# Graph attention layer with layer norm, masked softmax, ELU and residual

A Trainium2 kernel in raw Bass, and a series of changes to it. Each change is traced through the code, then its result is given.

The kernel normalises the rows of `x`, transposes them in `G` groups on the tensor engine, applies a ReLU as they leave PSUM, and forms the scores `s1` and `s2` and the products with `W`. The exponential of the leaky score splits into a positive and a negative factor, so attention becomes matmuls of two fp8 masks, built from `adj` and score signs, against scaled rows that `uv` keeps as fp16 high and low parts. The first two node blocks are summed while `uv` is still being filled; a hardware loop then handles the remaining pairs of blocks. The sync, GpSimd, scalar, vector and tensor engines each run their own list, ordered against one another only by semaphore counts. Much memory is shared: `x_sb`, `hn_t_low` and the `early` scratch lie inside `uv`, and the score and mean results use the `acc_plus` and `acc_minus` banks before the attention sums do.

## The inputs

The reference program's inputs, by name, type and shape:

~~~text
x: float32 [8192, 128]
adj: int32 [8192, 8192]
L0_gnn_W: float32 [128, 128]
L0_gnn_a: float32 [256, 1]
~~~

## The kernel

This version passes the check below.

~~~python
import concourse.bass as bass
from concourse import mybir
from contextlib import ExitStack
dt = mybir.dt
ALU = mybir.AluOpType
ACT = mybir.ActivationFunctionType
AX = mybir.AxisListType
RMAX = bass.bass_isa.ReduceOp.max
ALPHA = 0.2
EPS = 1e-5
PLUS, MINUS = 0x20, 0x10
NOEDGE = PLUS | MINUS
PLUS4, MINUS4 = PLUS * 0x01010101, MINUS * 0x01010101
MINUS_RESCALE = 4.0
FP16_TOP = 32768.0
def build(nc, x, adj, W, a, out):
    N, F = x.shape
    P = 128
    NB = N // P
    NQ = 4
    QC = N // NQ
    NH = 2
    CC = QC // NH
    NS = 4
    NT = CC // 128
    NK = 4
    NJ = NH * NT * NK
    NI = NB // 2
    CH = 2 * NH
    R = F + 1
    CW = CC // 4
    G = NJ // NK
    XP = 4
    GP = G // XP
    f32, f16, u32 = dt.float32, dt.float16, dt.uint32
    x_tiles = x.rearrange("(b p) f -> p b f", p=P)
    x_quarters = x.rearrange("(g m p) f -> g p m f", g=NQ, p=P)
    out_tiles = out.rearrange("(b p) f -> p b f", p=P)
    adj_view = adj.rearrange("(b s a) (g h c) -> g h a b s c", s=NS, a=32, g=NQ, h=NH)
    ctx = ExitStack()
    with ctx:
        def sb(name, shape, d):
            return ctx.enter_context(nc.sbuf_tensor(name, shape, d))
        def bank(name):
            return ctx.enter_context(nc.psum_tensor(name, [P, 512], f32))
        def sem(name):
            return ctx.enter_context(nc.semaphore(name))
        raw = sb("raw", [P, CH * NS * CC], dt.int32)
        noedge = sb("noedge", [P, NH, NS * CC], dt.uint8)
        code = sb("code", [P, NH, NS * CC], dt.int8)
        minus = sb("minus", [P, NH, NS * CW], u32)
        plus = sb("plus", [P, NH, NS * CW], u32)
        uv = sb("uv", [P, NJ, 4 * R], f16)
        s2row = sb("s2row", [P, QC], f32)
        s1bias = sb("s1bias", [P, NB, NS], f32)
        a_plus = sb("a_plus", [P, NB], f32)
        a_now = sb("a_now", [P, 2], f32)
        a_minus = sb("a_minus", [P, NB], f32)
        h_bound = sb("h_bound", [P, 1], f32)
        mean_h = sb("mean_h", [P, F], f32)
        scaled_plus = sb("scaled_plus", [P, 2, 2 * R], f32)
        both = sb("both", [P, 2, 2 * R], f32)
        sums = sb("sums", [P, 2, R], f32)
        empty = sb("empty", [P, 2], f32)
        den = sb("den", [P, 2], f32)
        rden = sb("rden", [P, 2], f32)
        rscale = sb("rscale", [P, 2], f32)
        ident = sb("ident", [P, P], f32)
        ones = sb("ones", [P, P], f32)
        w_sb = sb("w_sb", [P, F], f32)
        a_sb = sb("a_sb", [P, 2], f32)
        wa_rep = sb("wa_rep", [P, 2, 32], f32)
        colsum = sb("colsum", [P, G], f32)
        colmean = sb("colmean", [P, 1], f32)
        s1col = sb("s1col", [P, NB], f32)
        small = sb("small", [P, 13], f32)
        hn_t_high = sb("hn_t_high", [P, G // 2, NK * P], f32)
        bexp = sb("bexp", [P, 2, NJ], f32)
        bscaled = sb("bscaled", [P, 2, NJ], f32)
        uv_more = sb("uv_more", [P, 2, NK, F], f32)
        zmax = sb("zmax", [P, 3, NB], f32)
        hn = sb("hn", [P, 4, NQ, F], f32)
        slot_words = NS * CC
        raw_slot = [raw[:, q * slot_words:(q + 1) * slot_words].rearrange("p (s c) -> p s c", s=NS)
                    for q in range(CH)]
        uv_flat = uv[:, :, :].rearrange("p j c -> p (j c)")
        x_sb = uv_flat[:, 0:2 * NB * F].bitcast(f32).rearrange("p (m g f) -> p m g f", g=NQ, f=F)
        low_start = 3 * NJ // 4 * 4 * R
        hn_t_low = uv_flat[:, low_start:low_start + N].bitcast(f32).rearrange("p (m n) -> p m n", n=NK * P)
        hn_t = [hn_t_low[:, m, :] for m in range(G // 2)] + [hn_t_high[:, m, :] for m in range(G // 2)]
        ring2 = [t[:, :, :].rearrange("p i c -> p (i c)")[:, 0:NK * F].rearrange("p (k f) -> p k f", f=F)
                 for t in (scaled_plus, both)]
        uv32 = [[hn[:, 0, :, :], hn[:, 1, :, :]], [hn[:, 2, :, :], hn[:, 3, :, :]], ring2,
                [uv_more[:, w, :, :] for w in range(2)]]
        UVR = len(uv32)
        fallback, y, ymin, yexp, elu1, xres, result = [
            hn[:, i // 2, 2 * (i % 2):2 * (i % 2) + 2, :] for i in range(7)]
        early = uv_flat[:, low_start - N:low_start].bitcast(f32)
        sel = early[:, 0:NQ * P].rearrange("p (g q a) -> p g q a", g=NQ, q=NQ)
        ln = early[:, NQ * P:NQ * P + 8 * NB].rearrange("p (i b) -> p i b", b=NB)
        stats = early[:, NQ * P + 8 * NB:NQ * P + 14 * NB].rearrange("p (b i) -> p b i", i=6)
        s1_turned = early[:, NQ * P + 14 * NB:NQ * P + 22 * NB].rearrange("p (t a) -> p t a", a=32)
        later = NQ * P + 22 * NB
        w_t, w_sq, colmean_rep = [early[:, later + P * i:later + P * (i + 1)] for i in range(3)]
        s2_turned = uv_flat[:, 0:2 * NJ * 32].bitcast(f32).rearrange("p (j a) -> p j a", a=32)
        noedge_words = [noedge[:, h, :].bitcast(u32) for h in range(NH)]
        code_words = [code[:, h, :].bitcast(u32) for h in range(NH)]
        acc_plus = [bank(f"acc_plus{i}") for i in range(2)]
        acc_minus = [bank(f"acc_minus{i}") for i in range(2)]
        work = [bank(f"work{i}") for i in range(4)]
        s2_ps = acc_plus
        s1b_ps = acc_minus[0][:, 0:NS * NB]
        s1_ps = acc_minus[1]
        misc_ps = acc_minus[1]
        mean_ps = acc_minus[1][:, 0:F]
        x_landed = [sem(f"x_landed{i}") for i in range(XP)]
        w_landed = sem("w_landed")
        adj_landed = [sem(f"adj_landed{q}") for q in range(CH)]
        ident_ready = sem("ident_ready")
        ones_ready = sem("ones_ready")
        weights_step = sem("weights_step")
        pe_weights = sem("pe_weights")
        bound_root = sem("bound_root")
        stats_step = sem("stats_step")
        var_ready = sem("var_ready")
        root_ready = sem("root_ready")
        hn_act = sem("hn_act")
        centred = sem("centred")
        hn_pool = sem("hn_pool")
        turned = sem("turned")
        evac_dve = sem("evac_dve")
        evac_act = sem("evac_act")
        s1_mm = sem("s1_mm")
        s1_transposed = sem("s1_transposed")
        s1_spread_mm = sem("s1_spread_mm")
        s1bias_ready = sem("s1bias_ready")
        s1col_ready = sem("s1col_ready")
        minus_one = sem("minus_one")
        s2_mm = sem("s2_mm")
        s2_copied = sem("s2_copied")
        s2_step = sem("s2_step")
        s2max_ready = sem("s2max_ready")
        bexp_ready = sem("bexp_ready")
        aexp_ready = sem("aexp_ready")
        mean_step = sem("mean_step")
        mean_mm = sem("mean_mm")
        rstd_ready = sem("rstd_ready")
        s2_maxima = sem("s2_maxima")
        s2_turned_parts = sem("s2_turned_parts")
        bscaled_ready = sem("bscaled_ready")
        den_ready = sem("den_ready")
        h_mm = sem("h_mm")
        uv32_ready = sem("uv32_ready")
        high_ready = sem("high_ready")
        low_pool = sem("low_pool")
        low_dve = sem("low_dve")
        noedge_dve = sem("noedge_dve")
        noedge_act = sem("noedge_act")
        signs_ready = sem("signs_ready")
        code_ready = sem("code_ready")
        code_turned = sem("code_turned")
        masks_ready = sem("masks_ready")
        chunk_summed = sem("chunk_summed")
        pair_factors = sem("pair_factors")
        plus_scaled = sem("plus_scaled")
        both_added = sem("both_added")
        sums_ready = sem("sums_ready")
        finish_step = sem("finish_step")
        elu_exp = sem("elu_exp")
        xres_landed = sem("xres_landed")
        result_ready = sem("result_ready")
        result_stored = sem("result_stored")
        FINISH_STEPS = 10
        S_ACT = 1
        S_DVE = NS - S_ACT
        block = ctx.enter_context(nc.Block())
        def parity(n, q):
            return q % 2 if isinstance(n, int) and n == 0 else q // NH
        def half(n, q):
            return q // 2 if isinstance(n, int) and n == 0 else q % NH
        def load_adj(eng, n, q, quarters):
            for g in quarters:
                eng.dma_start(raw_slot[q][32 * g:32 * g + 32, :, :],
                              adj_view[g, half(n, q), :, 2 * n + parity(n, q), :, :]).then_inc(adj_landed[q], 16)
        def load_x(eng, i, quarters):
            for g in quarters:
                eng.dma_start(x_sb[:, GP * i:GP * (i + 1), g, :], x_quarters[g, :, GP * i:GP * (i + 1), :])\
                    .then_inc(x_landed[i], 16)
        def by_set(group):
            return group.rearrange("f (k g b) -> f k g b", k=NK, g=NQ)
        def by_node(bank_):
            return bank_[:, :].rearrange("f (g b k) -> f k g b", g=NQ, k=NK)
        def by_quarter(row, i):
            return row.rearrange("p (g t) -> p g t", g=NQ)[:, :, NK * XP * i:NK * XP * (i + 1)]
        def lows_pool(gr):
            return gr + 1 + (gr + 1) // 2
        def lows_dve(gr):
            return gr // 2 + 1
        def low_part(eng, gr, w):
            lo = uv[:, NK * gr:NK * gr + NK, 2 * R * w + R:2 * R * w + R + F]
            hi = uv[:, NK * gr:NK * gr + NK, 2 * R * w:2 * R * w + F]
            return eng.tensor_tensor(lo, uv32[gr % UVR][w], hi, ALU.subtract)
        @block.sync
        def _(sp):
            sp.dma_start(w_sb[:, :], W).then_inc(w_landed, 16)
            for i in range(2):
                sp.dma_start(a_sb[:, i:i + 1], a[i * F:(i + 1) * F, :]).then_inc(w_landed, 16)
            for i in range(XP):
                load_x(sp, i, range(NQ))
            for q in range(CH):
                load_adj(sp, 0, q, range(NQ))
            def load_iteration(n):
                for q in range(CH):
                    sp.wait_ge(noedge_dve, CH * n + q - CH + 1)
                    sp.wait_ge(noedge_act, CH * n + q - CH + 1)
                    load_adj(sp, n, q, (0, 1))
            load_iteration(1)
            sp.wait_ge(low_pool, lows_pool(G - 1))
            sp.wait_ge(low_dve, lows_dve(G - 1))
            sp.dma_start(xres[:, :, :], x_tiles[:, 0:2, :]).then_inc(xres_landed, 16)
            with sp.Fori(2, NI) as n:
                load_iteration(n)
                sp.wait_ge(result_ready, n - 1)
                sp.dma_start(out_tiles[:, bass.ds(2 * n - 4, 2), :], result[:, :, :])\
                    .then_inc(result_stored, 16)
                sp.dma_start(xres[:, :, :], x_tiles[:, bass.ds(2 * n - 2, 2), :]).then_inc(xres_landed, 16)
            sp.wait_ge(result_ready, NI - 1)
            sp.dma_start(out_tiles[:, NB - 4:NB - 2, :], result[:, :, :]).then_inc(result_stored, 16)
            sp.dma_start(xres[:, :, :], x_tiles[:, NB - 2:NB, :]).then_inc(xres_landed, 16)
            sp.wait_ge(result_ready, NI)
            sp.dma_start(out_tiles[:, NB - 2:NB, :], result[:, :, :]).then_inc(result_stored, 16)
            sp.wait_ge(result_stored, 16 * NI)
        @block.gpsimd
        def _(pool):
            pool.memset(ident[:, :], 0.0).then_inc(ident_ready, 1)
            pool.wait_ge(ident_ready, 1)
            pool.affine_select(out=ident[:, :], in_=ident[:, :], compare_op=ALU.not_equal, fill=1.0,
                               base=0, pattern=[[-1, P]], channel_multiplier=1).then_inc(ident_ready, 1)
            pool.wait_ge(ident_ready, 2)
            for g in range(NQ):
                for q in range(NQ):
                    pool.tensor_copy(sel[:, g, q, :], ident[:, 32 * g:32 * g + 32]).then_inc(ident_ready, 1)
            for i in range(XP):
                gr = GP * i + GP - 1
                part = slice(NQ * gr, NQ * gr + NQ)
                def along(row):
                    return ln[:, row, part].rearrange("p (g o) -> p g o", o=1).to_broadcast([P, NQ, F])
                pool.wait_ge(rstd_ready, i + 1)
                if i:
                    pool.wait_ge(turned, gr - 3)
                pool.tensor_tensor(hn[:, gr % 4, :, :], x_sb[:, gr, :, :], along(0), ALU.subtract)\
                    .then_inc(centred, 1)
                pool.wait_ge(centred, i + 1)
                pool.tensor_tensor(hn[:, gr % 4, :, :], hn[:, gr % 4, :, :], along(7), ALU.mult)\
                    .then_inc(hn_pool, 1)
            pool.wait_ge(s2_step, 1)
            pool.partition_all_reduce(small[:, 1:2], small[:, 0:1], P, RMAX).then_inc(s2max_ready, 1)
            for gr in range(G):
                for w in range(1 + gr % 2):
                    pool.wait_ge(high_ready, 2 * gr + w + 1)
                    low_part(pool, gr, w).then_inc(low_pool, 1)
        @block.scalar
        def _(act):
            def edge_bytes(n, q, load=None, first=False):
                c = CH * n + q
                slot = q % 2
                if load is not None:
                    act.wait_ge(noedge_dve, c - 1)
                    act.wait_ge(noedge_act, c - 1)
                    load_adj(act, *load, (2, 3))
                act.wait_ge(adj_landed[q], 64 * n + 64)
                if not first:
                    act.wait_ge(code_turned, c - 1)
                act.activation(noedge[:, slot, S_DVE * CC:].bitcast(dt.int8),
                               raw_slot[q][:, S_DVE:, :].rearrange("p s c -> p (s c)"),
                               ACT.Sign, scale=2.0, bias=small[:, 7:8]).then_inc(noedge_act, 1)
            def signs(n, q, groups):
                h, slot = half(n, q), q % 2
                for s in groups:
                    act.activation(code[:, slot, s * CC:(s + 1) * CC], s2row[:, h * CC:(h + 1) * CC],
                                   ACT.Sign, bias=s1bias_at(n, q, s)).then_inc(signs_ready, 1)
            def chunk(n, q, load=None):
                edge_bytes(n, q, load)
                signs(n, q, range(NS))
            def s1bias_at(n, q, s):
                b = 2 * n + parity(n, q)
                return s1bias[:, bass.ds(b, 1), s:s + 1].rearrange("p b s -> p (b s)")
            def scale_plus(pair, par):
                first = isinstance(pair, int) and pair == 0
                act.wait_ge(chunk_summed, CH * pair + (3 + par if first else NH * par + NH))
                act.wait_ge(pair_factors, pair + 1)
                act.activation(scaled_plus[:, par, :], acc_plus[par][:, 0:2 * R], ACT.Copy,
                               scale=a_now[:, par:par + 1]).then_inc(plus_scaled, 1)
            def fetch_factors(pair):
                act.activation(a_now[:, :], a_plus[:, bass.ds(2 * pair, 2)], ACT.Copy)\
                    .then_inc(pair_factors, 1)
            def elu_exponential(pair):
                act.wait_ge(finish_step, FINISH_STEPS * pair + 8)
                act.activation(yexp[:, :, :], ymin[:, :, :], ACT.Exp).then_inc(elu_exp, 1)
            def root(i):
                part = slice(i * NB // XP, (i + 1) * NB // XP)
                act.wait_ge(var_ready, i + 1)
                act.activation(ln[:, 2, part], ln[:, 1, part], ACT.Sqrt).then_inc(root_ready, 1)
            def normalise(gr):
                act.wait_ge(rstd_ready, gr // GP + 1)
                if gr >= 4:
                    act.wait_ge(turned, gr - 3)
                for g in range(NQ):
                    b = NQ * gr + g
                    ins = act.activation(hn[:, gr % 4, g, :], x_sb[:, gr, g, :], ACT.Identity,
                                         scale=ln[:, 7, b:b + 1], bias=ln[:, 3, b:b + 1])
                ins.then_inc(hn_act, 1)
            def evacuate(gr):
                act.wait_ge(turned, gr + 1)
                act.activation(by_set(hn_t[gr]), by_node(work[gr % 4]), ACT.Relu,
                               accum_out=colsum[:, gr:gr + 1]).then_inc(evac_act, 1)
            def s2_rows(i):
                act.wait_ge(s2_mm, i + 1)
                act.activation(s2row[:, 512 * i:512 * (i + 1)].rearrange("p (m b k) -> p m k b", k=NK, b=32),
                               s2_ps[i % 2][:, :].rearrange("p (m k b) -> p m k b", k=NK, b=32),
                               ACT.Copy).then_inc(s2_copied, 1)
            root(0)
            for gr in range(G):
                if gr % GP != GP - 1:
                    normalise(gr)
                if gr % GP == 1 and gr // GP + 1 < XP:
                    root(gr // GP + 1)
                if gr == 3:
                    act.wait_ge(weights_step, 4)
                    act.activation(small[:, 3:4], small[:, 2:3], ACT.Sqrt, scale=float(F)).then_inc(bound_root, 1)
                if gr >= 2 and gr % 2:
                    evacuate(gr - 2)
                if gr in (9, 13):
                    s2_rows(gr // 4 - 2)
            act.wait_ge(minus_one, 1)
            act.activation(small[:, 12:13], small[:, 7:8], ACT.Exp)
            edge_bytes(0, 0, first=True)
            edge_bytes(0, 1, first=True)
            evacuate(G - 1)
            s2_rows(2)
            s2_rows(3)
            act.wait_ge(s1bias_ready, 1)
            signs(0, 0, range(NS))
            def high_parts(gr):
                for w in range(2):
                    act.wait_ge(uv32_ready, 2 * gr + w + 1)
                    act.activation(uv[:, NK * gr:NK * gr + NK, 2 * R * w:2 * R * w + F],
                                   uv32[gr % UVR][w], ACT.Copy).then_inc(high_ready, 1)
            act.wait_ge(s2_turned_parts, XP)
            act.wait_ge(s2_step, 3)
            act.activation(bexp[:, 0, :], s2_turned[:, :, 0], ACT.Exp, bias=small[:, 4:5]).then_inc(bexp_ready, 1)
            act.activation(bexp[:, 1, :], s2_turned[:, :, 0], ACT.Exp, bias=small[:, 5:6],
                           scale=ALPHA).then_inc(bexp_ready, 1)
            high_parts(0)
            signs(0, 1, (0,))
            high_parts(1)
            signs(0, 1, (1,))
            high_parts(2)
            signs(0, 1, (2,))
            high_parts(3)
            signs(0, 1, (3,))
            high_parts(4)
            edge_bytes(0, 2, load=(1, 0))
            high_parts(5)
            signs(0, 2, (0,))
            high_parts(6)
            signs(0, 2, (1,))
            high_parts(7)
            signs(0, 2, (2, 3))
            high_parts(8)
            edge_bytes(0, 3, load=(1, 1))
            high_parts(9)
            signs(0, 3, (0,))
            high_parts(10)
            signs(0, 3, (1,))
            high_parts(11)
            signs(0, 3, (2, 3))
            high_parts(12)
            edge_bytes(1, 0, load=(1, 2))
            high_parts(13)
            signs(1, 0, (0,))
            high_parts(14)
            signs(1, 0, (1,))
            high_parts(15)
            signs(1, 0, (2, 3))
            act.wait_ge(s2_step, 6)
            act.activation(a_plus[:, :], zmax[:, 1, :], ACT.Exp).then_inc(aexp_ready, 1)
            act.activation(a_minus[:, :], zmax[:, 2, :], ACT.Exp).then_inc(aexp_ready, 1)
            chunk(1, 1, load=(1, 3))
            act.wait_ge(aexp_ready, 1)
            fetch_factors(0)
            scale_plus(0, 0)
            scale_plus(0, 1)
            chunk(1, 2, load=(2, 0))
            chunk(1, 3, load=(2, 1))
            elu_exponential(0)
            def iteration(n, last=False):
                chunk(n, 0, load=(n, 2))
                fetch_factors(n - 1)
                scale_plus(n - 1, 0)
                chunk(n, 1, load=(n, 3))
                chunk(n, 2, load=None if last else (n + 1, 0))
                scale_plus(n - 1, 1)
                chunk(n, 3, load=None if last else (n + 1, 1))
                elu_exponential(n - 1)
            with act.Fori(2, NI - 1) as n:
                iteration(n)
            iteration(NI - 1, last=True)
            act.wait_ge(plus_scaled, NB - 2)
            fetch_factors(NI - 1)
            scale_plus(NI - 1, 0)
            scale_plus(NI - 1, 1)
            elu_exponential(NI - 1)
        @block.vector
        def _(dve):
            dve.memset(ones[:, :], 1.0).then_inc(ones_ready, 1)
            dve.memset(small[:, 7:8], -1.0).then_inc(minus_one, 1)
            step = [0]
            def after(ins):
                step[0] += 1
                ins.then_inc(stats_step, 1)
                dve.wait_ge(stats_step, step[0])
            def variances(i):
                part = slice(i * NB // XP, (i + 1) * NB // XP)
                dve.wait_ge(x_landed[i], 16 * NQ)
                for b in range(i * NB // XP, (i + 1) * NB // XP):
                    ins = dve.bn_stats(stats[:, b, :], x_sb[:, b // NQ, b % NQ, :])
                after(ins)
                mean_e, m2_e = stats[:, part, 1], stats[:, part, 2]
                mean_o, m2_o = stats[:, part, 4], stats[:, part, 5]
                dve.tensor_tensor(ln[:, 3, part], mean_e, mean_o, ALU.add)
                dve.tensor_tensor(ln[:, 4, part], mean_e, mean_o, ALU.subtract)
                after(dve.tensor_tensor(ln[:, 5, part], m2_e, m2_o, ALU.add))
                dve.tensor_scalar(ln[:, 0, part], ln[:, 3, part], 0.5, None, ALU.mult)
                dve.tensor_scalar(ln[:, 5, part], ln[:, 5, part], 1.0 / F, EPS, ALU.mult, ALU.add)
                after(dve.tensor_tensor(ln[:, 6, part], ln[:, 4, part], ln[:, 4, part], ALU.mult))
                dve.scalar_tensor_tensor(ln[:, 1, part], ln[:, 6, part], 0.25, ln[:, 5, part],
                                         ALU.mult, ALU.add).then_inc(var_ready, 1)
            def inverse_roots(i):
                part = slice(i * NB // XP, (i + 1) * NB // XP)
                dve.wait_ge(root_ready, i + 1)
                after(dve.reciprocal(ln[:, 3, part], ln[:, 2, part]))
                after(dve.tensor_tensor(ln[:, 4, part], ln[:, 3, part], ln[:, 3, part], ALU.mult))
                after(dve.tensor_tensor(ln[:, 5, part], ln[:, 4, part], ln[:, 1, part], ALU.mult))
                after(dve.tensor_scalar(ln[:, 6, part], ln[:, 5, part], -0.5, 1.5, ALU.mult, ALU.add))
                after(dve.tensor_tensor(ln[:, 7, part], ln[:, 6, part], ln[:, 3, part], ALU.mult))
                dve.scalar_tensor_tensor(ln[:, 3, part], ln[:, 0, part], -1.0, ln[:, 7, part],
                                         ALU.mult, ALU.mult).then_inc(rstd_ready, 1)
            def evacuate(groups):
                for gr in groups:
                    dve.wait_ge(turned, gr + 1)
                    dve.tensor_scalar(by_set(hn_t[gr]), by_node(work[gr % 4]), 0.0, None, ALU.max, ALU.add,
                                      accum_out=colsum[:, gr:gr + 1]).then_inc(evac_dve, 1)
            def weights():
                dve.wait_ge(w_landed, 48)
                dve.tensor_tensor(w_sq, w_sb[:, :], w_sb[:, :], ALU.mult).then_inc(weights_step, 1)
                dve.wait_ge(pe_weights, 1)
                dve.tensor_copy(w_t, misc_ps[:, 0:F]).then_inc(weights_step, 1)
            def weights_end():
                dve.wait_ge(ones_ready, 1)
                dve.wait_ge(pe_weights, 3)
                for i in range(2):
                    ins = dve.tensor_scalar(wa_rep[:, i, :], ones[:, 0:32], misc_ps[:, 128 + i:129 + i], None,
                                            ALU.mult)
                ins.then_inc(weights_step, 1)
                dve.reduce_max(small[:, 2:3], misc_ps[:, 256:256 + F], AX.X).then_inc(weights_step, 1)
            def bound():
                dve.wait_ge(bound_root, 1)
                dve.tensor_scalar(h_bound[:, :], small[:, 3:4], 1e-30, None, ALU.max).then_inc(weights_step, 1)
                dve.wait_ge(weights_step, 5)
                dve.reciprocal(small[:, 6:7], h_bound[:, :]).then_inc(weights_step, 1)
            def s1_turn(i):
                dve.wait_ge(s1_mm, i + 1)
                if i:
                    dve.wait_ge(s1_spread_mm, i)
                dve.transpose(s1_turned[:, :, :], s1_ps[:, :].rearrange("p (t a) -> p t a", a=32))\
                    .then_inc(s1_transposed, 1)
            def s1_copy(i):
                dve.wait_ge(s1_spread_mm, i + 1)
                dve.tensor_copy(by_quarter(s1bias[:, :, :].rearrange("p b s -> p (b s)"), i),
                                by_quarter(s1b_ps, i)).then_inc(s1bias_ready, 1)
            def s2_largest(i):
                dve.wait_ge(s2_copied, i + 1)
                dve.reduce_max(small[:, 8 + i:9 + i], s2row[:, 512 * i:512 * (i + 1)], AX.X).then_inc(s2_maxima, 1)
            def s2_turn(i):
                if i == 0:
                    dve.wait_ge(hn_act, GP - 1)
                    dve.wait_ge(hn_pool, 1)
                dve.transpose(s2_turned[:, 16 * i:16 * (i + 1), :].rearrange("p (t k) a -> p t k a", k=NK),
                              s2row[:, 512 * i:512 * (i + 1)].rearrange("p (t b k) -> p t k b", b=32, k=NK))\
                    .then_inc(s2_turned_parts, 1)
            def denominators(h):
                sets = slice(NJ // NH * h, NJ // NH * (h + 1))
                for w in range(2):
                    dve.tensor_scalar(uv[:, sets, 2 * R * w + F], bexp[:, w, sets], FP16_TOP, None,
                                      ALU.mult).then_inc(den_ready, 1)
                dve.wait_ge(den_ready, 4 * h + 2)
                for w in range(2):
                    dve.scalar_tensor_tensor(uv[:, sets, 2 * R * w + R + F], bexp[:, w, sets], FP16_TOP,
                                             uv[:, sets, 2 * R * w + F], ALU.mult, ALU.subtract)\
                        .then_inc(den_ready, 1)
            def constants():
                dve.wait_ge(s1bias_ready, XP)
                for s in range(NS):
                    rows = slice(32 * s, 32 * s + 32)
                    ins = dve.tensor_copy(s1col[rows, :], s1bias[rows, :, s])
                ins.then_inc(s1col_ready, 1)
                dve.wait_ge(s1col_ready, 1)
                dve.tensor_scalar(zmax[:, 0, :], s1col[:, :], small[:, 1:2], None, ALU.add).then_inc(s2_step, 1)
                dve.wait_ge(s2_step, 4)
                dve.tensor_scalar(zmax[:, 1, :], zmax[:, 0, :], 1.0 - ALPHA, 0.0, ALU.mult, ALU.min)\
                    .then_inc(s2_step, 1)
                dve.tensor_scalar(zmax[:, 2, :], zmax[:, 0, :], ALPHA - 1.0, 0.0, ALU.mult, ALU.min)\
                    .then_inc(s2_step, 1)
            def edge_bytes(n, q, first=False):
                c = CH * n + q
                slot = q % 2
                dve.wait_ge(adj_landed[q], 64 * n + 64)
                if not first:
                    dve.wait_ge(code_ready, c - 1)
                dve.tensor_scalar(noedge[:, slot, 0:S_DVE * CC],
                                  raw_slot[q][:, 0:S_DVE, :].rearrange("p s c -> p (s c)"),
                                  0.0, float(NOEDGE), ALU.is_le, ALU.mult).then_inc(noedge_dve, 1)
            def codes(n, q):
                c = CH * n + q
                slot = q % 2
                dve.wait_ge(noedge_dve, c + 1)
                dve.wait_ge(noedge_act, c + 1)
                dve.wait_ge(signs_ready, NS * c + NS)
                dve.scalar_tensor_tensor(code_words[slot], code_words[slot], MINUS4, noedge_words[slot],
                                         ALU.bitwise_xor, ALU.bitwise_or).then_inc(code_ready, 1)
            def masks(n, q, first=False):
                c = CH * n + q
                slot = q % 2
                dve.wait_ge(code_ready, c + 1)
                if not first:
                    dve.wait_ge(chunk_summed, c - 1)
                dve.transpose(minus[:, slot, :].rearrange("p (t s a) -> p s t a", s=NS, a=32),
                              code_words[slot].rearrange("p (s t b) -> p s t b", s=NS, b=32))\
                    .then_inc(code_turned, 1)
                dve.wait_ge(code_turned, c + 1)
                dve.tensor_scalar(plus[:, slot, :], minus[:, slot, :], PLUS4, PLUS4,
                                  ALU.bitwise_and, ALU.bitwise_xor).then_inc(masks_ready, 1)
                dve.tensor_scalar(minus[:, slot, :], minus[:, slot, :], MINUS4, MINUS4,
                                  ALU.bitwise_and, ALU.bitwise_xor).then_inc(masks_ready, 1)
            def chunk(n, q):
                edge_bytes(n, q)
                codes(n, q)
                masks(n, q)
            def add_minus(b, par):
                dve.wait_ge(plus_scaled, b + 1)
                dve.scalar_tensor_tensor(both[:, par, :], acc_minus[par][:, 0:2 * R], a_minus[:, bass.ds(b, 1)],
                                         scaled_plus[:, par, :], ALU.mult, ALU.add).then_inc(both_added, 1)
                dve.wait_ge(both_added, b + 1)
                dve.tensor_tensor(sums[:, par, :], both[:, par, 0:R], both[:, par, R:2 * R],
                                  ALU.add).then_inc(sums_ready, 1)
            def finish(pair):
                base = FINISH_STEPS * pair
                dve.wait_ge(sums_ready, 2 * pair + 2)
                dve.tensor_scalar(empty[:, :], sums[:, :, F], 0.0, None, ALU.is_equal).then_inc(finish_step, 1)
                dve.scalar_tensor_tensor(den[:, :], sums[:, :, F], 0.0, sums[:, :, F],
                                         ALU.is_equal, ALU.add).then_inc(finish_step, 1)
                dve.wait_ge(finish_step, base + 2)
                dve.reciprocal(rden[:, :], den[:, :]).then_inc(finish_step, 1)
                dve.wait_ge(finish_step, base + 3)
                dve.tensor_scalar(rscale[:, :], rden[:, :], h_bound[:, :], None, ALU.mult).then_inc(finish_step, 1)
                dve.wait_ge(finish_step, base + 4)
                for par in range(2):
                    dve.tensor_scalar(fallback[:, par, :], mean_h[:, :], empty[:, par:par + 1], None,
                                      ALU.mult).then_inc(finish_step, 1)
                dve.wait_ge(finish_step, base + 6)
                for par in range(2):
                    ins = dve.scalar_tensor_tensor(y[:, par, :], sums[:, par, 0:F], rscale[:, par:par + 1],
                                                   fallback[:, par, :], ALU.mult, ALU.add)
                ins.then_inc(finish_step, 1)
                dve.wait_ge(finish_step, base + 7)
                dve.tensor_scalar(ymin[:, :, :], y[:, :, :], 0.0, None, ALU.min).then_inc(finish_step, 1)
            def finish_elu(pair):
                base = FINISH_STEPS * pair
                dve.wait_ge(elu_exp, pair + 1)
                dve.tensor_scalar(yexp[:, :, :], yexp[:, :, :], -1.0, None, ALU.add).then_inc(finish_step, 1)
                dve.wait_ge(finish_step, base + 9)
                dve.scalar_tensor_tensor(elu1[:, :, :], y[:, :, :], 0.0, yexp[:, :, :],
                                         ALU.max, ALU.add).then_inc(finish_step, 1)
                dve.wait_ge(finish_step, base + 10)
                dve.wait_ge(xres_landed, 16 * pair + 16)
            def put_result(pair, first=False):
                if not first:
                    dve.wait_ge(result_stored, 16 * pair)
                dve.tensor_tensor(result[:, :, :], elu1[:, :, :], xres[:, :, :], ALU.add)\
                    .then_inc(result_ready, 1)
            variances(0)
            inverse_roots(0)
            weights()
            variances(1)
            weights_end()
            evacuate((0,))
            inverse_roots(1)
            bound()
            variances(2)
            evacuate((2,))
            inverse_roots(2)
            evacuate((4,))
            variances(3)
            inverse_roots(3)
            evacuate((6,))
            s1_turn(0)
            edge_bytes(0, 0, first=True)
            evacuate((8,))
            s2_largest(0)
            s2_turn(0)
            s1_copy(0)
            evacuate((10,))
            s1_turn(1)
            s2_largest(1)
            s2_turn(1)
            evacuate((12,))
            s1_copy(1)
            edge_bytes(0, 1, first=True)
            evacuate((14,))
            s1_turn(2)
            s2_largest(2)
            s2_turn(2)
            s2_largest(3)
            dve.wait_ge(s2_maxima, XP)
            dve.reduce_max(small[:, 0:1], small[:, 8:12], AX.X).then_inc(s2_step, 1)
            s2_turn(3)
            dve.wait_ge(s2max_ready, 1)
            dve.tensor_scalar(small[:, 4:5], small[:, 1:2], -1.0, None, ALU.mult).then_inc(s2_step, 1)
            dve.tensor_scalar(small[:, 5:6], small[:, 1:2], -ALPHA, None, ALU.mult).then_inc(s2_step, 1)
            s1_turn(3)
            dve.wait_ge(evac_act, G // 2)
            dve.wait_ge(evac_dve, G // 2)
            dve.reduce_sum(colmean[:, :], colsum[:, :], AX.X).then_inc(mean_step, 1)
            dve.wait_ge(mean_step, 1)
            dve.tensor_scalar(colmean_rep, ones[:, :], colmean[:, :], 1.0 / N,
                              ALU.mult, ALU.mult).then_inc(mean_step, 1)
            s1_copy(2)
            dve.wait_ge(bexp_ready, 2)
            dve.wait_ge(weights_step, 6)
            for w in range(2):
                dve.tensor_scalar(bscaled[:, w, :], bexp[:, w, :], small[:, 6:7], FP16_TOP,
                                  ALU.mult, ALU.mult).then_inc(bscaled_ready, 1)
            dve.wait_ge(bscaled_ready, 2)
            def scaled_factors(gr):
                dve.wait_ge(h_mm, gr + 1)
                if gr >= UVR:
                    dve.wait_ge(low_pool, lows_pool(gr - UVR))
                    if gr % 2 == 0:
                        dve.wait_ge(low_dve, lows_dve(gr - UVR))
                h4 = work[gr % 4][:, :].rearrange("p (k f) -> p k f", k=NK)
                for w in range(2):
                    factor = bscaled[:, w, NK * gr:NK * gr + NK].rearrange("p (k o) -> p k o", o=1)\
                        .to_broadcast([P, NK, F])
                    dve.tensor_tensor(uv32[gr % UVR][w], h4, factor, ALU.mult).then_inc(uv32_ready, 1)
            def low(gr):
                dve.wait_ge(high_ready, 2 * gr + 2)
                low_part(dve, gr, 1).then_inc(low_dve, 1)
            scaled_factors(0)
            denominators(0)
            codes(0, 0)
            low(0)
            s1_copy(3)
            masks(0, 0, first=True)
            scaled_factors(1)
            scaled_factors(2)
            dve.wait_ge(mean_mm, 1)
            dve.tensor_copy(mean_h[:, :], mean_ps).then_inc(mean_step, 1)
            scaled_factors(3)
            low(2)
            scaled_factors(4)
            codes(0, 1)
            masks(0, 1, first=True)
            scaled_factors(5)
            low(4)
            edge_bytes(0, 2)
            scaled_factors(6)
            scaled_factors(7)
            dve.wait_ge(h_mm, G // 2)
            denominators(1)
            low(6)
            constants()
            codes(0, 2)
            scaled_factors(8)
            scaled_factors(9)
            masks(0, 2)
            low(8)
            edge_bytes(0, 3)
            scaled_factors(10)
            scaled_factors(11)
            low(10)
            codes(0, 3)
            scaled_factors(12)
            masks(0, 3)
            low(12)
            scaled_factors(13)
            edge_bytes(1, 0)
            scaled_factors(14)
            scaled_factors(15)
            low(14)
            codes(1, 0)
            masks(1, 0)
            dve.wait_ge(aexp_ready, 2)
            dve.tensor_scalar(a_minus[:, :], a_minus[:, :], MINUS_RESCALE, None, ALU.mult).then_inc(aexp_ready, 1)
            dve.wait_ge(aexp_ready, 3)
            add_minus(0, 0)
            add_minus(1, 1)
            def iteration(n, first=False):
                if not first:
                    chunk(n, 0)
                chunk(n, 1)
                if not first:
                    add_minus(2 * n - 1, 1)
                finish(n - 1)
                chunk(n, 2)
                chunk(n, 3)
                finish_elu(n - 1)
                put_result(n - 1, first=first)
                add_minus(2 * n, 0)
            iteration(1, first=True)
            with dve.Fori(2, NI) as n:
                iteration(n)
            add_minus(NB - 1, 1)
            finish(NI - 1)
            finish_elu(NI - 1)
            put_result(NI - 1)
        @block.tensor
        def _(pe):
            pe.wait_ge(w_landed, 48)
            pe.wait_ge(ident_ready, 2)
            pe.transpose(misc_ps[:, 0:F], w_sb[:, :], ident[:, :]).then_inc(pe_weights, 1)
            pe.wait_ge(weights_step, 2)
            pe.matmul(misc_ps[:, 256:256 + F], ones[:, :], w_sq, start=True, stop=True)\
                .then_inc(pe_weights, 1)
            pe.matmul(misc_ps[:, 128:130], w_t, a_sb[:, :], start=True, stop=True).then_inc(pe_weights, 1)
            def evacuated(upto):
                if upto >= 1:
                    pe.wait_ge(evac_dve, (upto + 1) // 2)
                if upto >= 2:
                    pe.wait_ge(evac_act, upto // 2)
            def scores_along(i):
                evacuated(4 * i + 4)
                if i >= 2:
                    pe.wait_ge(s2_copied, i - 1)
                part = hn_t_low if i < 2 else hn_t_high[:, :, :]
                view = part.rearrange("f m (k g b) -> f g (m k) b", k=NK, g=NQ)
                first = GP * NK * (i % 2)
                for g in range(NQ):
                    ins = pe.matmul(s2_ps[i % 2][32 * g:32 * g + 32, :], wa_rep[:, 1, :],
                                    view[:, g, first:first + GP * NK, :], start=True, stop=True)
                ins.then_inc(s2_mm, 1)
                if i:
                    pe.wait_ge(s1_transposed, i)
                view = part.rearrange("f m (k g b) -> f g m b k", k=NK, g=NQ)
                first = GP * (i % 2)
                for g in range(NQ):
                    ins = pe.matmul(s1_ps[32 * g:32 * g + 32, :], wa_rep[:, 0, :],
                                    view[:, g, first:first + GP, :, :], start=True, stop=True)
                ins.then_inc(s1_mm, 1)
            def s1_spread(i):
                pe.wait_ge(s1_transposed, i + 1)
                if i:
                    pe.wait_ge(s1bias_ready, i)
                pe.wait_ge(ident_ready, 2 + NQ * NQ)
                for g in range(NQ):
                    ins = pe.matmul(by_quarter(s1b_ps, i)[:, g, :], sel[:, g, :, :].rearrange("p q a -> p (q a)"),
                                    s1_turned[:, :, 0], start=True, stop=True)
                ins.then_inc(s1_spread_mm, 1)
            def h_group(gr):
                if gr >= 4:
                    pe.wait_ge(uv32_ready, 2 * gr - 6)
                for k in range(NK):
                    ins = pe.matmul(work[gr % 4][:, P * k:P * (k + 1)], hn_t[gr][:, P * k:P * (k + 1)],
                                    w_sb[:, :], start=True, stop=True)
                ins.then_inc(h_mm, 1)
            for gr in range(G):
                if gr % GP == GP - 1:
                    pe.wait_ge(hn_pool, gr // GP + 1)
                else:
                    pe.wait_ge(hn_act, gr + 1 - gr // GP)
                evacuated(gr - 3)
                for k in range(NQ):
                    ins = pe.transpose(work[gr % 4][:, P * k:P * (k + 1)], hn[:, gr % 4, k, :], ident[:, :])
                ins.then_inc(turned, 1)
                if gr == GP + 2:
                    pe.wait_ge(weights_step, 4)
                if gr % GP == 2 and gr >= GP:
                    scores_along(gr // GP - 1)
                if gr % GP == 0 and gr >= 2 * GP:
                    s1_spread(gr // GP - 2)
            scores_along(XP - 1)
            for gr in range(4):
                h_group(gr)
            s1_spread(XP - 2)
            s1_spread(XP - 1)
            pe.wait_ge(mean_step, 2)
            pe.matmul(mean_ps, colmean_rep, w_sb[:, :], start=True, stop=True).then_inc(mean_mm, 1)
            plus8 = [plus[:, i, :].bitcast(dt.float8e4).rearrange("p (t i k) -> p t k i", t=NT, k=NK)
                     for i in range(2)]
            minus8 = [minus[:, i, :].bitcast(dt.float8e4).rearrange("p (t i k) -> p t k i", t=NT, k=NK)
                      for i in range(2)]
            def products(par, slot, gr):
                for k in range(NK):
                    j = NK * gr + k
                    ends = dict(start=(j == 0), stop=(j == NJ - 1))
                    pe.matmul(acc_plus[par][:, 0:2 * R], plus8[slot][:, gr % NT, k, :], uv[:, j, 0:2 * R], **ends)
                    ins = pe.matmul(acc_minus[par][:, 0:2 * R], minus8[slot][:, gr % NT, k, :],
                                    uv[:, j, 2 * R:4 * R], **ends)
                return ins
            def chunk(n, q):
                pe.wait_ge(masks_ready, 2 * CH * n + 2 * q + 2)
                pe.ldweights(uv[:, 0, 0:P], tile_position=(0, 0))
                for t in range(NT):
                    ins = products(q // NH, q % 2, NT * (q % NH) + t)
                ins.then_inc(chunk_summed, 1)
            pe.wait_ge(s2_copied, XP)
            pe.wait_ge(s1bias_ready, XP)
            def first_products(par, gr):
                pe.wait_ge(low_pool, lows_pool(gr))
                pe.wait_ge(low_dve, lows_dve(gr))
                if gr % NT == 0:
                    pe.wait_ge(den_ready, 4 * (gr // NT) + 4)
                    pe.wait_ge(masks_ready, 4 * (gr // NT) + 2 * par + 2)
                ins = products(par, par, gr)
                if gr % NT == NT - 1:
                    ins.then_inc(chunk_summed, 1)
            for first in range(0, G, NT):
                for gr in range(first, first + 4):
                    if gr + 4 < G:
                        h_group(gr + 4)
                    first_products(0, gr)
                if first == 0:
                    pe.wait_ge(mean_step, 3)
                for gr in range(first + 4, first + 8):
                    if gr + 4 < G:
                        h_group(gr + 4)
                    first_products(0, gr)
                    first_products(1, gr - 4)
                for gr in range(first + 4, first + 8):
                    first_products(1, gr)
            with pe.Fori(1, NI) as n:
                for q in range(CH):
                    if q % NH == 0:
                        pe.wait_ge(both_added, 2 * n + q // NH - 1)
                    chunk(n, q)
_INS = ['x', 'adj', 'L0_gnn_W', 'L0_gnn_a']
def kernel(**inputs):
    import numpy as _np
    import concourse.bacc as _bacc
    from concourse.bass_utils import run_bass_kernel_spmd as _run
    nc = _bacc.Bacc("TRN2", target_bir_lowering=False, num_devices=1)
    arrays, args = {}, []
    for name in _INS:
        arr = _np.ascontiguousarray(inputs[name])
        arrays[f"in_{name}_dram"] = arr
        args.append(nc.dram_tensor(f"in_{name}_dram", arr.shape, mybir.dt.from_np(arr.dtype),
                                   kind="ExternalInput").ap())
    args.append(nc.dram_tensor("out_dram", tuple(inputs['x'].shape), dt.float32, kind="ExternalOutput").ap())
    build(nc, *args)
    r = _run(nc, [arrays], core_ids=[0])
    return r.results[0]["out_dram"]
~~~

## The check

Each version is built for the chip and then run in the instruction-level simulator with its race detector on. The run must end, and the outputs must be finite and agree with the reference within bounds. A version can fail by a data race (a PSUM bank conflict among them), a semaphore race, a deadlock, NaN or inf, wrong values, a read of memory that it has not written, or a refusal by the build. The simulator fills memory that was never written with NaN and refuses most reads of bytes that still belong to an earlier tile.

## Change 1, to the kernel above

~~~diff
--- before.py
+++ after.py
@@ -340,7 +340,7 @@
             s2_rows(2)
             s2_rows(3)
             act.wait_ge(s1bias_ready, 1)
-            signs(0, 0, range(NS))
+            signs(0, 0, (0, 1))
             def high_parts(gr):
                 for w in range(2):
                     act.wait_ge(uv32_ready, 2 * gr + w + 1)
@@ -351,6 +351,7 @@
             act.activation(bexp[:, 0, :], s2_turned[:, :, 0], ACT.Exp, bias=small[:, 4:5]).then_inc(bexp_ready, 1)
             act.activation(bexp[:, 1, :], s2_turned[:, :, 0], ACT.Exp, bias=small[:, 5:6],
                            scale=ALPHA).then_inc(bexp_ready, 1)
+            signs(0, 0, (2, 3))
             high_parts(0)
             signs(0, 1, (0,))
             high_parts(1)
@@ -386,10 +387,12 @@
             act.wait_ge(s2_step, 6)
             act.activation(a_plus[:, :], zmax[:, 1, :], ACT.Exp).then_inc(aexp_ready, 1)
             act.activation(a_minus[:, :], zmax[:, 2, :], ACT.Exp).then_inc(aexp_ready, 1)
-            chunk(1, 1, load=(1, 3))
             act.wait_ge(aexp_ready, 1)
             fetch_factors(0)
+            edge_bytes(1, 1, load=(1, 3))
+            signs(1, 1, (0,))
             scale_plus(0, 0)
+            signs(1, 1, (1, 2, 3))
             scale_plus(0, 1)
             chunk(1, 2, load=(2, 0))
             chunk(1, 3, load=(2, 1))
@@ -635,7 +638,6 @@
             dve.wait_ge(mean_step, 1)
             dve.tensor_scalar(colmean_rep, ones[:, :], colmean[:, :], 1.0 / N,
                               ALU.mult, ALU.mult).then_inc(mean_step, 1)
-            s1_copy(2)
             dve.wait_ge(bexp_ready, 2)
             dve.wait_ge(weights_step, 6)
             for w in range(2):
@@ -657,18 +659,20 @@
                 dve.wait_ge(high_ready, 2 * gr + 2)
                 low_part(dve, gr, 1).then_inc(low_dve, 1)
             scaled_factors(0)
+            codes(0, 0)
             denominators(0)
-            codes(0, 0)
             low(0)
-            s1_copy(3)
             masks(0, 0, first=True)
             scaled_factors(1)
+            s1_turn(3)
+            s1_copy(2)
             scaled_factors(2)
+            scaled_factors(3)
+            s1_copy(3)
+            low(2)
+            scaled_factors(4)
             dve.wait_ge(mean_mm, 1)
             dve.tensor_copy(mean_h[:, :], mean_ps).then_inc(mean_step, 1)
-            scaled_factors(3)
-            low(2)
-            scaled_factors(4)
             codes(0, 1)
             masks(0, 1, first=True)
             scaled_factors(5)
@@ -679,21 +683,21 @@
             dve.wait_ge(h_mm, G // 2)
             denominators(1)
             low(6)
+            scaled_factors(8)
+            codes(0, 2)
             constants()
-            codes(0, 2)
-            scaled_factors(8)
             scaled_factors(9)
-            masks(0, 2)
             low(8)
             edge_bytes(0, 3)
             scaled_factors(10)
+            masks(0, 2)
             scaled_factors(11)
             low(10)
+            scaled_factors(12)
             codes(0, 3)
-            scaled_factors(12)
+            scaled_factors(13)
             masks(0, 3)
             low(12)
-            scaled_factors(13)
             edge_bytes(1, 0)
             scaled_factors(14)
             scaled_factors(15)
@@ -738,24 +742,26 @@
                     pe.wait_ge(evac_dve, (upto + 1) // 2)
                 if upto >= 2:
                     pe.wait_ge(evac_act, upto // 2)
-            def scores_along(i):
+            def quarters_of(i):
+                part = hn_t_low if i < 2 else hn_t_high[:, :, :]
+                sets = part.rearrange("f m (k g b) -> f g (m k) b", k=NK, g=NQ)
+                nodes = part.rearrange("f m (k g b) -> f g m b k", k=NK, g=NQ)
+                first = GP * (i % 2)
+                return sets[:, :, NK * first:NK * (first + GP), :], nodes[:, :, first:first + GP, :, :]
+            def s2_along(i):
                 evacuated(4 * i + 4)
                 if i >= 2:
                     pe.wait_ge(s2_copied, i - 1)
-                part = hn_t_low if i < 2 else hn_t_high[:, :, :]
-                view = part.rearrange("f m (k g b) -> f g (m k) b", k=NK, g=NQ)
-                first = GP * NK * (i % 2)
                 for g in range(NQ):
                     ins = pe.matmul(s2_ps[i % 2][32 * g:32 * g + 32, :], wa_rep[:, 1, :],
-                                    view[:, g, first:first + GP * NK, :], start=True, stop=True)
+                                    quarters_of(i)[0][:, g, :, :], start=True, stop=True)
                 ins.then_inc(s2_mm, 1)
+            def s1_along(i):
                 if i:
                     pe.wait_ge(s1_transposed, i)
-                view = part.rearrange("f m (k g b) -> f g m b k", k=NK, g=NQ)
-                first = GP * (i % 2)
                 for g in range(NQ):
                     ins = pe.matmul(s1_ps[32 * g:32 * g + 32, :], wa_rep[:, 0, :],
-                                    view[:, g, first:first + GP, :, :], start=True, stop=True)
+                                    quarters_of(i)[1][:, g, :, :, :], start=True, stop=True)
                 ins.then_inc(s1_mm, 1)
             def s1_spread(i):
                 pe.wait_ge(s1_transposed, i + 1)
@@ -785,13 +791,17 @@
                 if gr == GP + 2:
                     pe.wait_ge(weights_step, 4)
                 if gr % GP == 2 and gr >= GP:
-                    scores_along(gr // GP - 1)
+                    s2_along(gr // GP - 1)
+                    s1_along(gr // GP - 1)
                 if gr % GP == 0 and gr >= 2 * GP:
                     s1_spread(gr // GP - 2)
-            scores_along(XP - 1)
-            for gr in range(4):
-                h_group(gr)
+            s2_along(XP - 1)
+            h_group(0)
+            h_group(1)
+            s1_along(XP - 1)
             s1_spread(XP - 2)
+            h_group(2)
+            h_group(3)
             s1_spread(XP - 1)
             pe.wait_ge(mean_step, 2)
             pe.matmul(mean_ps, colmean_rep, w_sb[:, :], start=True, stop=True).then_inc(mean_mm, 1)
~~~

The change reorders sign, factor, mask and mean work on three engines, splits `scores_along`, and adds an `s1_turn(3)` call while keeping the earlier one. Two things are to be checked: whether both writes of `s1_turned` are ordered against the `s1_spread` calls that read it, and whether the vector order around `s1_copy`, `scaled_factors` and `masks` leaves every tensor-engine wait reachable.

`s1_turn(0)` to `s1_turn(2)` raise `s1_transposed` to 3; the kept call makes it 4 and the added one 5. Both calls for part 3 await `s1_spread_mm` 3, so `s1_spread(2)` has read `s1_turned` first. `s1_spread(3)` awaits 4 and also `s1bias_ready` 3, raised by `s1_copy(2)`, which is queued behind the added call. The Trainium skill ("PSUM — Partial Sum Buffer") says that the vector queue is strict FIFO, so `s1_copy(2)` runs after that call. Both calls turn the same `s1_ps`, so they write equal bytes, and the mean matmul into that bank stands behind `s1_spread(3)`.

`h_group(0)` and `h_group(1)` precede `s1_along(3)`; `h_group(2)` and `h_group(3)` precede `s1_spread(3)`. So `scaled_factors(0)` to `scaled_factors(3)` find `h_mm` 1 to 4, and `s1_copy(3)` gives `s1bias_ready` 4 before `scaled_factors(4)` needs `h_group(4)`. `masks(0, 2)` awaits `chunk_summed` 1 from `first_products(0, 7)`, whose last vector need, `low(6)`, is earlier in the list; `scaled_factors(10)` ahead of it needs `h_group(10)`, issued before `first_products(0, 6)`. `masks(0, 3)` awaits 2, from `first_products(1, 7)`. No tensor wait depends on itself.

Verdict: it passes the check.

Result: the version passed the check.

## Change 2, on top of change 1

~~~diff
--- before.py
+++ after.py
@@ -171,6 +171,7 @@
         result_ready = sem("result_ready")
         result_stored = sem("result_stored")
         FINISH_STEPS = 10
+        LOW_DVE = (0, 2, 4, 6)
         S_ACT = 1
         S_DVE = NS - S_ACT
         block = ctx.enter_context(nc.Block())
@@ -192,10 +193,10 @@
             return bank_[:, :].rearrange("f (g b k) -> f k g b", g=NQ, k=NK)
         def by_quarter(row, i):
             return row.rearrange("p (g t) -> p g t", g=NQ)[:, :, NK * XP * i:NK * XP * (i + 1)]
+        def lows_dve(gr):
+            return len([g for g in LOW_DVE if g <= gr])
         def lows_pool(gr):
-            return gr + 1 + (gr + 1) // 2
-        def lows_dve(gr):
-            return gr // 2 + 1
+            return 2 * (gr + 1) - lows_dve(gr)
         def low_part(eng, gr, w):
             lo = uv[:, NK * gr:NK * gr + NK, 2 * R * w + R:2 * R * w + R + F]
             hi = uv[:, NK * gr:NK * gr + NK, 2 * R * w:2 * R * w + F]
@@ -256,7 +257,7 @@
             pool.wait_ge(s2_step, 1)
             pool.partition_all_reduce(small[:, 1:2], small[:, 0:1], P, RMAX).then_inc(s2max_ready, 1)
             for gr in range(G):
-                for w in range(1 + gr % 2):
+                for w in range(1 if gr in LOW_DVE else 2):
                     pool.wait_ge(high_ready, 2 * gr + w + 1)
                     low_part(pool, gr, w).then_inc(low_pool, 1)
         @block.scalar
@@ -631,7 +632,6 @@
             dve.wait_ge(s2max_ready, 1)
             dve.tensor_scalar(small[:, 4:5], small[:, 1:2], -1.0, None, ALU.mult).then_inc(s2_step, 1)
             dve.tensor_scalar(small[:, 5:6], small[:, 1:2], -ALPHA, None, ALU.mult).then_inc(s2_step, 1)
-            s1_turn(3)
             dve.wait_ge(evac_act, G // 2)
             dve.wait_ge(evac_dve, G // 2)
             dve.reduce_sum(colmean[:, :], colsum[:, :], AX.X).then_inc(mean_step, 1)
@@ -648,8 +648,7 @@
                 dve.wait_ge(h_mm, gr + 1)
                 if gr >= UVR:
                     dve.wait_ge(low_pool, lows_pool(gr - UVR))
-                    if gr % 2 == 0:
-                        dve.wait_ge(low_dve, lows_dve(gr - UVR))
+                    dve.wait_ge(low_dve, lows_dve(gr - UVR))
                 h4 = work[gr % 4][:, :].rearrange("p (k f) -> p k f", k=NK)
                 for w in range(2):
                     factor = bscaled[:, w, NK * gr:NK * gr + NK].rearrange("p (k o) -> p k o", o=1)\
@@ -659,16 +658,16 @@
                 dve.wait_ge(high_ready, 2 * gr + 2)
                 low_part(dve, gr, 1).then_inc(low_dve, 1)
             scaled_factors(0)
+            s1_turn(3)
+            s1_copy(2)
             codes(0, 0)
             denominators(0)
             low(0)
             masks(0, 0, first=True)
+            s1_copy(3)
             scaled_factors(1)
-            s1_turn(3)
-            s1_copy(2)
             scaled_factors(2)
             scaled_factors(3)
-            s1_copy(3)
             low(2)
             scaled_factors(4)
             dve.wait_ge(mean_mm, 1)
@@ -685,23 +684,19 @@
             low(6)
             scaled_factors(8)
             codes(0, 2)
-            constants()
             scaled_factors(9)
-            low(8)
             edge_bytes(0, 3)
             scaled_factors(10)
             masks(0, 2)
+            constants()
             scaled_factors(11)
-            low(10)
             scaled_factors(12)
             codes(0, 3)
             scaled_factors(13)
             masks(0, 3)
-            low(12)
             edge_bytes(1, 0)
             scaled_factors(14)
             scaled_factors(15)
-            low(14)
             codes(1, 0)
             masks(1, 0)
             dve.wait_ge(aexp_ready, 2)
~~~

The change gives GpSimd all low parts from group 8 on through `LOW_DVE`, keeps one `s1_turn(3)`, after `scaled_factors(0)`, and moves `s1_copy` and `constants`. Two things are to be checked: whether `lows_pool` and `lows_dve` match the increments made before each reuse of `uv32` and read of `uv`, and whether `s1_turn(3)` and `s1_copy(2)` release `s1_spread(XP - 1)` without a circular wait.

`LOW_DVE` holds groups 0, 2, 4 and 6. GpSimd makes one increment for each of these and two for every other group: 12 through group 7 and 28 through group 15. `lows_pool` gives `2 * (gr + 1) - lows_dve(gr)`, so 12 and 28, and `lows_dve` stops at 4, matching `low(0)`, `low(2)`, `low(4)` and `low(6)` left on the vector list. `scaled_factors(8)` awaits counts 7 and 3, and `low(4)` is ahead of it; `scaled_factors(10)` awaits 10 and 4, and `low(6)` is ahead; `scaled_factors(12)` awaits 14, both parts of group 8. `first_products` uses the same two functions, and each low part waits for the high part it reads.

The tensor engine issues `h_group(0)`, `h_group(1)`, `s1_along(3)` and `s1_spread(2)` on counts that `s1_turn(2)` and `s1_copy(1)` have given. `scaled_factors(0)` therefore has `h_mm` 1, and `s1_turn(3)` has `s1_mm` 4 and `s1_spread_mm` 3. It makes `s1_transposed` 4; `s1_copy(2)` makes `s1bias_ready` 3. `h_group(2)` and `h_group(3)` wait for nothing, so `s1_spread(XP - 1)` runs and `s1_copy(3)` finds `s1_spread_mm` 4.

Verdict: it passes the check.

Result: the version passed the check.

## Change 3, on top of change 1

~~~diff
--- before.py
+++ after.py
@@ -387,12 +387,10 @@
             act.wait_ge(s2_step, 6)
             act.activation(a_plus[:, :], zmax[:, 1, :], ACT.Exp).then_inc(aexp_ready, 1)
             act.activation(a_minus[:, :], zmax[:, 2, :], ACT.Exp).then_inc(aexp_ready, 1)
+            chunk(1, 1, load=(1, 3))
             act.wait_ge(aexp_ready, 1)
             fetch_factors(0)
-            edge_bytes(1, 1, load=(1, 3))
-            signs(1, 1, (0,))
             scale_plus(0, 0)
-            signs(1, 1, (1, 2, 3))
             scale_plus(0, 1)
             chunk(1, 2, load=(2, 0))
             chunk(1, 3, load=(2, 1))
@@ -631,7 +629,6 @@
             dve.wait_ge(s2max_ready, 1)
             dve.tensor_scalar(small[:, 4:5], small[:, 1:2], -1.0, None, ALU.mult).then_inc(s2_step, 1)
             dve.tensor_scalar(small[:, 5:6], small[:, 1:2], -ALPHA, None, ALU.mult).then_inc(s2_step, 1)
-            s1_turn(3)
             dve.wait_ge(evac_act, G // 2)
             dve.wait_ge(evac_dve, G // 2)
             dve.reduce_sum(colmean[:, :], colsum[:, :], AX.X).then_inc(mean_step, 1)
~~~

The change returns the scalar engine to a whole `chunk(1, 1)` before `fetch_factors(0)` and removes the earlier of two `s1_turn(3)` calls. Two things are to be checked: whether the remaining `s1_turn(3)` raises `s1_transposed` to the count `s1_spread(XP - 1)` awaits without a cycle, and whether `chunk(1, 1)` can finish before `scale_plus(0, 0)` has freed anything it needs.

The remaining `s1_turn(3)` is the fourth to raise `s1_transposed`, and it follows `scaled_factors(1)`. It awaits `s1_mm` 4 and `s1_spread_mm` 3. The tensor engine reaches both through `h_group(0)`, `h_group(1)`, `s1_along(3)` and `s1_spread(2)`, which need `s1_transposed` 3, `s1bias_ready` 2 and `ident_ready` 18, all given earlier. The vector work ahead of the call needs `h_mm` 1 and 2, `signs_ready` 4 and `high_ready` 2. The scalar engine gives the last two after `s2_turned_parts` 4 and `s2_step` 3, also earlier vector work. `s1_copy(2)` follows, so `s1_spread(XP - 1)` finds counts 4 and 3.

`chunk(1, 1)` has index 5. Its load awaits `noedge_dve` 4 and `noedge_act` 4, from the `edge_bytes(0, 3)` calls. It then awaits `adj_landed[1]` 128, whose second 64 come from `load_iteration(1)` and from the scalar call with `load=(1, 1)`, and `code_turned` 4 from `masks(0, 3)`. That mask awaits `chunk_summed` 2, raised by `first_products(1, 7)`. Nothing here reads `scaled_plus`, `plus_scaled` or `both_added`; `plus_scaled` is first wanted by `add_minus(0, 0)`, behind `masks(1, 0)`. The chunk ends, then `fetch_factors(0)` and `scale_plus(0, 0)` follow.

Verdict: it passes the check.

Result: the version passed the check.

## Change 4, on top of change 1

~~~diff
--- before.py
+++ after.py
@@ -631,13 +631,13 @@
             dve.wait_ge(s2max_ready, 1)
             dve.tensor_scalar(small[:, 4:5], small[:, 1:2], -1.0, None, ALU.mult).then_inc(s2_step, 1)
             dve.tensor_scalar(small[:, 5:6], small[:, 1:2], -ALPHA, None, ALU.mult).then_inc(s2_step, 1)
-            s1_turn(3)
             dve.wait_ge(evac_act, G // 2)
             dve.wait_ge(evac_dve, G // 2)
             dve.reduce_sum(colmean[:, :], colsum[:, :], AX.X).then_inc(mean_step, 1)
             dve.wait_ge(mean_step, 1)
             dve.tensor_scalar(colmean_rep, ones[:, :], colmean[:, :], 1.0 / N,
                               ALU.mult, ALU.mult).then_inc(mean_step, 1)
+            s1_copy(2)
             dve.wait_ge(bexp_ready, 2)
             dve.wait_ge(weights_step, 6)
             for w in range(2):
@@ -659,20 +659,18 @@
                 dve.wait_ge(high_ready, 2 * gr + 2)
                 low_part(dve, gr, 1).then_inc(low_dve, 1)
             scaled_factors(0)
+            denominators(0)
             codes(0, 0)
-            denominators(0)
             low(0)
+            s1_copy(3)
             masks(0, 0, first=True)
             scaled_factors(1)
-            s1_turn(3)
-            s1_copy(2)
             scaled_factors(2)
+            dve.wait_ge(mean_mm, 1)
+            dve.tensor_copy(mean_h[:, :], mean_ps).then_inc(mean_step, 1)
             scaled_factors(3)
-            s1_copy(3)
             low(2)
             scaled_factors(4)
-            dve.wait_ge(mean_mm, 1)
-            dve.tensor_copy(mean_h[:, :], mean_ps).then_inc(mean_step, 1)
             codes(0, 1)
             masks(0, 1, first=True)
             scaled_factors(5)
~~~

The change removes both printed `s1_turn(3)` calls, returns `s1_copy(2)` to before the `bexp_ready` wait, and moves `denominators(0)`, `s1_copy(3)` and the `mean_h` copy earlier. Two things are to be checked: whether `s1_transposed` still reaches the count that `s1_spread(XP - 1)` awaits, and whether the `mean_mm` wait can be met at its new place before `scaled_factors(3)`.

Each `s1_turn` raises `s1_transposed` by one. The vector list now holds `s1_turn(0)`, `s1_turn(1)` and `s1_turn(2)`, so the count ends at 3. `s1_spread(2)` awaits 3 and `s1bias_ready` 2 and lifts `s1_spread_mm` to 3; `s1_copy(2)` lifts `s1bias_ready` to 3. `h_group(2)` and `h_group(3)` have no wait. `s1_spread(XP - 1)` then stops the tensor engine at `pe.wait_ge(s1_transposed, i + 1)`, wanting 4.

The vector engine passes `scaled_factors(0)`, `denominators(0)`, `codes(0, 0)` and `low(0)`, and in `s1_copy(3)` awaits `s1_spread_mm` 4, owed by the stopped spread. `scaled_factors(1)` is queued behind it, so `uv32_ready` stays at 2. The scalar engine's `high_parts(1)` wants 3, and GpSimd's first part of group 1 wants `high_ready` 3.

At the second place the mean matmul is issued after `s1_spread(XP - 1)`, so `mean_mm` stays 0 and that wait could not be met either. It lies behind `s1_copy(3)` on the vector list, so `s1_copy(3)` is met first. No engine can move another, and the kernel deadlocks.

Verdict: it deadlocks.

Result: the version deadlocked.

~~~text
DeadlockException: Deadlock detected!
simulate(): machine quiescent with 40 timeline(s) still parked — deadlock:
  core 0 I-1044: parked on SemWait { wait: SyncWait { sync_type: semaphore, id: 125, ant_name: Some("s1_spread_mm"), wait_mode: sem_ge_imm, wait_value: Some(4), wait_reg: None }, receive_overhead_ns: 7 }
  core 0 I-1046: parked on DeviceAcquire { device: Engine { engine: DVE, component: WAIT_STAGE }, role: OTHER, parts: DeviceParts { mask: 65535, mode: 0 } }
  core 0 I-1048: parked on DeviceAcquire { device: Engine { engine: DVE, component: WAIT_STAGE }, role: OTHER, parts: DeviceParts { mask: 65535, mode: 0 } }
  core 0 I-1049: parked on DeviceAcquire { device: Engine { engine: DVE, component: WAIT_STAGE }, role: OTHER, parts: DeviceParts { mask: 65535, mode: 0 } }
[cut]
~~~
